# A change to a kernel

A Trainium2 kernel in raw Bass. Each change is traced through the code before it is run; then its result is given, and at the end why.

## The inputs

The reference program's inputs, by name, type and shape:

~~~text
dense_ctx: float32 [512, 16]
ids: int32 [512, 32]
tbl_0: float32 [1250, 32]
tbl_1: float32 [12500, 32]
tbl_2: float32 [1250, 32]
tbl_3: float32 [1000, 32]
tbl_4: float32 [125000, 32]
tbl_5: float32 [1000, 32]
tbl_6: float32 [12500, 32]
tbl_7: float32 [1250, 32]
tbl_8: float32 [12500, 32]
tbl_9: float32 [12500, 32]
tbl_10: float32 [1000, 32]
tbl_11: float32 [1250, 32]
tbl_12: float32 [125000, 32]
tbl_13: float32 [12500, 32]
tbl_14: float32 [125000, 32]
tbl_15: float32 [1000, 32]
tbl_16: float32 [125000, 32]
tbl_17: float32 [1250, 32]
tbl_18: float32 [12500, 32]
tbl_19: float32 [125000, 32]
tbl_20: float32 [125000, 32]
tbl_21: float32 [12500, 32]
tbl_22: float32 [1000, 32]
tbl_23: float32 [1250, 32]
tbl_24: float32 [125000, 32]
tbl_25: float32 [1250, 32]
tbl_26: float32 [1250, 32]
tbl_27: float32 [1250, 32]
tbl_28: float32 [1250, 32]
tbl_29: float32 [1000, 32]
tbl_30: float32 [1000, 32]
tbl_31: float32 [1000, 32]
W_top1: float32 [272, 512]
b_top1: float32 [512]
W_top2: float32 [512, 256]
b_top2: float32 [256]
W_top3: float32 [256, 1]
L0_rec_filter_0: float32 [1, 1024, 128]
L0_rec_filter_1: float32 [1, 4096, 128]
~~~

## The kernel

This version passes the check below. Lines that stand in the diff are not repeated here, as marked.

~~~python
from contextlib import ExitStack
import concourse.bass as bass
from concourse import mybir
ALU = mybir.AluOpType
ACT = mybir.ActivationFunctionType
F32 = mybir.dt.float32
F32R = mybir.dt.float32r
I32 = mybir.dt.int32
P = 128
N_IN_FLIGHT = 4
def cin_tower(nc, dense_ctx, ids, tables, W_top1, b_top1, W_top2, b_top2, W_top3,
              filter_0, filter_1, eye, fold_scale, out):
    B, D_CTX = dense_ctx.shape
    F = ids.shape[1]
    D = tables[0].shape[1]
    N = filter_0.shape[2]
    H1 = W_top1.shape[1]
    H2 = W_top2.shape[1]
    BT = B // P
    DC = 4
    C = DC * P
    CPB = D // DC
    CHUNKS = BT * CPB
    ROWS = F + 16
    KT = 4
    J = N // 32
    G = F // 4
    GS = G // 2
# ... lines 29 to 34 stand in the diff
    xt = nc.dram_tensor("xt_scratch", (CHUNKS, ROWS, C), F32).ap()
    w0_mm = nc.dram_tensor("w0_second_index_twice", (F, 2 * F, N), F32).ap()
    w0_hh = nc.dram_tensor("w0_first_index_twice", (2 * F, F, N), F32).ap()
    CH = ROWS * C
    with ExitStack() as ctx:
        def sb(name, shape, dt=F32):
            return ctx.enter_context(nc.sbuf_tensor(name, shape, dt))
        def psum(name, shape):
            return ctx.enter_context(nc.psum_tensor(name, shape, F32))
        def sem(name):
            return ctx.enter_context(nc.semaphore(name))
# ... lines 46 to 52 stand in the diff
        idx = sb("idx", [P, F], I32)
        emb = sb("emb", [P, F * D])
        emb_sorted = sb("emb_sorted", [P, CPB, F * DC])
        xt_stage = sb("xt_stage", [P, CPB, P])
        xa = sb("xa", [P, 2, G, C])
        xb = sb("xb", [P, KT, C])
        xm = sb("xm", [P, C])
        x16 = sb("x16", [3 * F, 2, C])
        prev = sb("prev", [P, 2, C])
        prev_rep = sb("prev_rep", [P, 2, J, C])
        relu1 = sb("relu1", [P, 2, C])
        hi = sb("hi", [P, R, 2, C], F32R)
        lo = sb("lo", [P, R, 2, C], F32R)
        whole = sb("whole", [P, R, 2, C])
        small = sb("small", [3 * F, C])
        small_split = sb("small_split", [3 * F, C], F32R)
        w1_raw = sb("w1_raw", [P, J, GS, N])
        w1_hi = sb("w1_hi", [P, J, GS, N], F32R)
        w1_lo = sb("w1_lo", [P, J, GS, N], F32R)
        w1_whole = sb("w1_whole", [P, J, G - GS, N])
        w0_a = sb("w0_a", [P, KT, N])
        w0_b = sb("w0_b", [P, KT, N])
        w0_hi = sb("w0_hi", [P, KT, N], F32R)
        w0_lo = sb("w0_lo", [P, KT, N], F32R)
        w16 = sb("w16", [3 * F, N])
        w16_split = sb("w16_split", [3 * F, N], F32R)
        sum0 = sb("sum0", [P, C])
        sum1 = sb("sum1", [P, C])
        half_sum = sb("half_sum", [P, 2, 2 * P])
        pooled0 = sb("pooled0", [P, BT, P])
        pooled1 = sb("pooled1", [P, BT + 1, P])
        ctx_in = sb("ctx_in", [P, BT, D_CTX])
        ctx_t = sb("ctx_t", [D_CTX, B])
        wt1_sb = sb("wt1_sb", [P, 2, H1])
        wt1_ctx = sb("wt1_ctx", [D_CTX, H1])
        wt2_sb = sb("wt2_sb", [P, H1 // P, H2])
        wt3_sb = sb("wt3_sb", [P, H2 // P])
        bt1_sb = sb("bt1_sb", [P, H1 // P])
        bt2_sb = sb("bt2_sb", [P, H2 // P])
# ... lines 92 to 97 stand in the diff
        w0_loaded = sem("w0_loaded")
        w1_loaded = sem("w1_loaded")
        tower_loaded = sem("tower_loaded")
# ... lines 101 to 112 stand in the diff
        product_ready = sem("product_ready")
        hi_ready = sem("hi_ready")
        lo_ready = sem("lo_ready")
        split_used = sem("split_used")
        small_ready = sem("small_ready")
        small_hi_ready = sem("small_hi_ready")
        small_lo_ready = sem("small_lo_ready")
        whole_ready = sem("whole_ready")
        whole_free = sem("whole_free")
        l0_done = sem("l0_done")
        l0_evacuated = sem("l0_evacuated")
        l1_cleared = sem("l1_cleared")
        l1_evacuated = sem("l1_evacuated")
        summed0 = sem("summed0")
        summed1 = sem("summed1")
        folded0 = sem("folded0")
        folded1 = sem("folded1")
        ctx_turned = sem("ctx_turned")
        ctx_ready = sem("ctx_ready")
        tower_mm = sem("tower_mm")
        tower_relu = sem("tower_relu")
        y_ready = sem("y_ready")
        y_written = sem("y_written")
# ... lines 136 to 148 stand in the diff
        def dram(tensor, offset, dims):
            return bass.AP(tensor.tensor, offset, dims)
        block = ctx.enter_context(nc.Block())
        @block.sync
        def _(sp):
            sp.dma_start(idx[:], ids[0:P, :]).then_inc(ids_loaded, 16)
            sp.dma_start(identity[:], eye).then_inc(consts_loaded, 16)
            sp.dma_start(halves[:], fold_scale).then_inc(consts_loaded, 16)
            sp.dma_start(ctx_in[:], dense_ctx.rearrange("(t p) f -> p t f", p=P)).then_inc(consts_loaded, 16)
            for j in range(J):
                for g in range(G):
                    dst = w1_raw[:, j, g, :] if g < GS else w1_whole[:, j, g - GS, :]
                    src = dram(filter_1, (g * N + 32 * j) * N, [[N, 32], [G * N * N, 4], [1, N]])
                    sp.dma_start(dst, src).then_inc(w1_loaded, 16)
            def work_out(x):
                return sp.snap(sp.to_reg(x))
# ... lines 165 to 185 stand in the diff
            def replicate_prev(q):
                for j in range(J):
# ... lines 188 to 203 stand in the diff
                    c_plus_2, prev_copies = value(c + 2), value(J * c + 1)
                    wholes, wholes_after = value(L1_PAIRS * c + 1), value(L1_PAIRS * (c + 1))
                    products_after = value(split_base(c) + L1_PAIRS)
                    if not last:
                        sp.wait_ge(small_ready, c_plus_2)
                        load_l0(next_but_one)
                    if not (last and par):
                        sp.wait_ge(l0_evacuated, c_plus_2)
                        sp.wait_ge(prev_in_psum, prev_copies)
                        sp.wait_ge(whole_ready, wholes)
                        replicate_prev(1 - par)
                    if not last:
# ... lines 216 to 235 stand in the diff
            def fold(which, total, summed, count, folded, before, dst):
                pool.wait_ge(summed, count)
                pool.tensor_tensor(half_sum[:, which, :], total[:, 0:2 * P], total[:, 2 * P:C],
                                   ALU.add).then_inc(folded, 1)
# ... lines 240 to 245 stand in the diff
                for k in range(L1_PAIRS):
                    j, g = k // (GS // 2), GS + 2 * (k % (GS // 2))
                    if k == 0:
                        pool.wait_ge(xa_loaded[par], 16 * (bt * (CPB // 2) + dg // 2 + 1))
                        pool.wait_ge(prev_replicated[par], 16 * J * (bt * (CPB // 2) + dg // 2 + 1))
                    pool.wait_ge(whole_free, L1_PAIRS * c + k + 1)
# ... lines 252 to 259 stand in the diff
                            pool.wait_ge(folded1, 2 * bt + 2)
                            pool.tensor_tensor(sum1[:], relu1[:, 0, :], relu1[:, 1, :], ALU.add).then_inc(summed1, 2)
                        else:
                            pool.wait_ge(summed1, c + 2)
                            pool.tensor_tensor(sum1[:], sum1[:], relu1[:, par, :], ALU.add).then_inc(summed1, 1)
                        if dg == 0:
                            fold(1, sum1, summed1, c + 3, folded1, 2 * bt, pooled1[:, bt, :])
                    if k == 5 and dg != CPB - 1:
                        pool.wait_ge(l0_evacuated, c + 2)
                        if dg == 0:
                            pool.wait_ge(folded0, 2 * bt + 1)
                            pool.tensor_tensor(sum0[:], prev[:, 0, :], prev[:, 1, :], ALU.add).then_inc(summed0, 2)
                        else:
                            pool.wait_ge(summed0, c + 2)
# ... lines 274 to 290 stand in the diff
                act.dma_start(dram(w0_mm, r * F * N, [[2 * F * N, F], [1, F * N]]),
                              dram(filter_0, 0, [[F * N, F], [1, F * N]])).then_inc(w0_doubled, 16)
                act.dma_start(dram(w0_hh, r * F * F * N, [[F * N, F], [1, F * N]]),
                              dram(filter_0, 0, [[F * N, F], [1, F * N]])).then_inc(w0_doubled, 16)
            act.wait_ge(w0_doubled, 64)
            act.dma_start(w0_a[:], dram(w0_mm, 0, [[(2 * F + 1) * N, F], [KT * N, 4], [1, KT * N]])).then_inc(
                w0_loaded, 16)
            for t in range(KT):
                act.dma_start(w0_b[:, t, :], dram(w0_hh, t * F * N, [[(F + 1) * N, F], [KT * F * N, 4], [1, N]])
                              ).then_inc(w0_loaded, 16)
            for r in range(3):
                act.dma_start(w16[F * r:F * (r + 1)], dram(w0_mm, 16 * N, [[(2 * F + 1) * N, F], [1, N]])).then_inc(
                    w0_loaded, 16)
            act.dma_start(wt1_sb[:], W_top1[0:2 * P, :].rearrange("(t p) n -> p t n", p=P)).then_inc(tower_loaded, 16)
            act.dma_start(wt1_ctx[:], W_top1[2 * N:2 * N + D_CTX, :]).then_inc(tower_loaded, 16)
            act.dma_start(wt2_sb[:], W_top2.rearrange("(t p) n -> p t n", p=P)).then_inc(tower_loaded, 16)
            with nc.allow_non_contiguous_dma(reason="a few hundred words, once"):
                act.dma_start(wt3_sb[:], W_top3.rearrange("(t p) n -> p (t n)", p=P)).then_inc(tower_loaded, 16)
                act.dma_start(bt1_sb[:], b_top1.rearrange("(t p) -> p t", p=P)).then_inc(tower_loaded, 16)
                act.dma_start(bt2_sb[:], b_top2.rearrange("(t p) -> p t", p=P)).then_inc(tower_loaded, 16)
            act.wait_ge(w0_loaded, 16 * (KT + 4))
            act.activation(w16_split[:], w16[:], ACT.Copy).then_inc(w_hi_ready, 1)
            act.wait_ge(w0_folded, 2)
            act.activation(w0_hi[:], w0_a[:], ACT.Copy).then_inc(w_hi_ready, 1)
            act.wait_ge(w1_loaded, 16 * J * G)
# ... lines 316 to 334 stand in the diff
            def small_high(c):
                act.wait_ge(small_ready, c + 1)
                act.activation(small_split[:], small[:], ACT.Copy).then_inc(small_hi_ready, 1)
# ... lines 338 to 356 stand in the diff
                    if k % 2 == 0:
                        j = k // 2 + 1
                        if j < J:
                            act.wait_ge(product_ready, base + k if k else base - L0_PAIRS)
                            act.activation(prev_ps[:, j % 2, :], prev_rep[:, par, j, :], ACT.Copy).then_inc(
                                prev_in_psum, 1)
                        elif not (last and par):
                            act.wait_ge(product_ready, base + k)
                            act.wait_ge(prev_replicated[1 - par], 16 * J * (it + 1 + par))
                            act.activation(prev_ps[:, 0, :], prev_rep[:, 1 - par, 0, :], ACT.Copy).then_inc(
                                prev_in_psum, 1)
                    act.wait_ge(split_used, base + k - R + 1)
                    split_high(base + k, b0 + k)
                    if k == 1:
                        act.wait_ge(l1_cleared, 1)
                        act.wait_ge(whole_free, L1_PAIRS * c + R)
                        act.wait_ge(summed1, c + 1)
                        act.activation(relu1[:, par, :], acc1[:], ACT.Relu).then_inc(l1_evacuated, 1)
# ... lines 375 to 390 stand in the diff
            act.wait_ge(summed1, CHUNKS + 1)
            act.activation(relu1[:, 0, :], acc1[:], ACT.Relu).then_inc(l1_evacuated, 1)
            act.wait_ge(tower_loaded, 16 * 6)
            for q in range(H1 // P):
# ... lines 395 to 402 stand in the diff
            act.activation(y, acc0[0:1, :], ACT.Copy).then_inc(y_ready, 1)
        @block.vector
        def _(dve):
            dve.memset(acc1[:], 0.0).then_inc(l1_cleared, 1)
            dve.wait_ge(consts_loaded, 48)
            dve.wait_ge(w0_loaded, 16 * (4 + KT))
            dve.tensor_tensor(w0_a[:], w0_a[:], w0_b[:], ALU.add).then_inc(w0_folded, 1)
            dve.wait_ge(w0_folded, 1)
            dve.tensor_scalar(w0_a[:, 0, :], w0_a[:, 0, :], halves[:, 0:1], None, ALU.mult).then_inc(w0_folded, 1)
            dve.wait_ge(w0_folded, 2)
            dve.wait_ge(w_hi_ready, 2)
            dve.tensor_tensor(w0_lo[:], w0_a[:], w0_hi[:].bitcast(F32), ALU.subtract).then_inc(w_lo_ready, 1)
            low_third = w16_split[2 * F:3 * F]
            dve.tensor_tensor(low_third, w16[2 * F:3 * F], low_third.bitcast(F32), ALU.subtract).then_inc(w_lo_ready, 1)
            dve.wait_ge(w_hi_ready, 3)
            dve.tensor_tensor(w1_lo[:], w1_raw[:], w1_hi[:].bitcast(F32), ALU.subtract).then_inc(w_lo_ready, 1)
            def low(n, slot):
# ... lines 420 to 447 stand in the diff
                pairs = L1_PAIRS if last else PAIRS
                dve.wait_ge(xa_loaded[par], 16 * (it + 1))
                for k in range(pairs):
                    dve.wait_ge(lo_ready, base + k - 1)
                    if k < L1_PAIRS:
                        j, g = k // 2, 2 * (k % 2)
                        if k % 2 == 0:
                            dve.wait_ge(prev_in_psum, J * c + j + 1)
                        dve.tensor_tensor(prod[:, (b0 + k) % 2], xa[:, par, g:g + 2, :],
                                          prev_ps[:, j % 2, None, :].to_broadcast([P, 2, C]),
# ... lines 458 to 464 stand in the diff
                        low(base + k - 1, b0 + k - 1)
                if not last:
                    dve.wait_ge(small_lo_ready, c + 2)
                    small_product()
                dve.wait_ge(split_used, base + pairs - R)
                low(base + pairs - 1, b0 + pairs - 1)
                if not last:
                    small_low(c + 2)
            with dve.Fori(0, CHUNKS // 2 - 1) as it:
                for par in range(2):
# ... lines 475 to 480 stand in the diff
            pe.wait_ge(consts_loaded, 48)
            for t in range(BT):
# ... lines 483 to 496 stand in the diff
                return pe.matmul(acc, w_lo, v_hi, start=False, stop=stop)
            def layer0(c, n, slot):
                for t in range(KT):
                    if t % 2 == 0:
                        pe.wait_ge(lo_ready, n + t // 2 + 1)
                    s = (slot + t // 2) % R
                    mm = three_passes(acc0[:], w0_hi[:, t, :], w0_lo[:, t, :], hi[:, s, t % 2, :],
                                      lo[:, s, t % 2, :], t == 0, False)
                    if t % 2 == 1:
# ... lines 506 to 517 stand in the diff
                for k in range(L1_PAIRS):
                    j, g = k // 2, 2 * (k % 2)
                    s = (b0 + k) % R
                    pe.wait_ge(lo_ready, base + k + 1)
                    for u in range(2):
                        mm = three_passes(acc1[:], w1_hi[:, j, g + u, :], w1_lo[:, j, g + u, :],
                                          hi[:, s, u, :], lo[:, s, u, :], k == 0 and u == 0, False)
                    mm.then_inc(split_used, 1)
                    pe.wait_ge(whole_ready, L1_PAIRS * c + k + 1)
                    for u in range(2):
# ... lines 528 to 559 stand in the diff
            mm.then_inc(tower_mm, 1)
def kernel(**inputs):
    import numpy as np
    import concourse.bacc as bacc
    from concourse.bass_utils import run_bass_kernel_spmd
    nc = bacc.Bacc("TRN2", target_bir_lowering=False, num_devices=1)
    arrays = {}
    def given(name, a):
        arrays[f"in_{name}"] = np.ascontiguousarray(a)
        a = arrays[f"in_{name}"]
        return nc.dram_tensor(f"in_{name}", a.shape, mybir.dt.from_np(a.dtype), kind="ExternalInput").ap()
    n_fields = inputs["ids"].shape[1]
    scale = np.ones((P, 1), np.float32)
    scale[::4] = 0.5
    args = [given("dense_ctx", inputs["dense_ctx"]), given("ids", inputs["ids"]),
            [given(f"tbl_{f}", inputs[f"tbl_{f}"]) for f in range(n_fields)]]
    args += [given(n, inputs[n]) for n in ("W_top1", "b_top1", "W_top2", "b_top2", "W_top3",
                                           "L0_rec_filter_0", "L0_rec_filter_1")]
    args += [given("eye", np.eye(P, dtype=np.float32)), given("fold_scale", scale)]
    y = nc.dram_tensor("y", (inputs["ids"].shape[0], 1), F32, kind="ExternalOutput").ap()
    cin_tower(nc, *args, y)
    r = run_bass_kernel_spmd(nc, [arrays], core_ids=[0])
    return r.results[0]["y"]
~~~

## The check

Each version is built for the chip and then run in the instruction-level simulator with its race detector on. The run must end, and the outputs must be finite and agree with the reference within bounds. A version can fail by a data race, a semaphore race, a deadlock, NaN or inf, wrong values, a read of memory that it has not written, or a refusal by the build. The simulator fills memory that was never written with NaN and refuses most reads of bytes that still belong to an earlier tile.

## Change 1, to the kernel above

~~~diff
--- before.py
+++ after.py
@@ -29,6 +29,7 @@
     L1_PAIRS = J * GS // 2
     L0_PAIRS = KT // 2
     PAIRS = L1_PAIRS + L0_PAIRS
+    EARLY = 3 * F // 4
     R = N_IN_FLIGHT
     assert (F, D, N, B % P) == (32, 32, 128, 0)
     assert (2 * PAIRS) % R == 0 and (2 * L0_PAIRS) % R == 0 and L1_PAIRS % R == 0
@@ -46,7 +47,6 @@
         acc0 = psum("acc0", [P, C])
         acc1 = psum("acc1", [P, C])
         prev_ps = psum("prev_ps", [P, 2, C])
-        turn_ps = prev_ps[:, 1, :]
         prod = psum("prod", [P, 2, 2, C])
         identity = sb("identity", [P, P])
         halves = sb("halves", [P, 1])
@@ -92,6 +92,9 @@
         h1 = xa[:, 0, 0:H1 // P, :]
         h2 = xa[:, 1, 0:H2 // P, :]
         y = small[0:1, :]
+        first_xb = prev_rep[:, 1]
+        first_xm = relu1[:, 1, :]
+        first_x16 = whole[0:3 * F, R - 1]
         ids_loaded = sem("ids_loaded")
         consts_loaded = sem("consts_loaded")
         w0_doubled = sem("w0_doubled")
@@ -101,12 +104,14 @@
         w0_folded = sem("w0_folded")
         w_hi_ready = sem("w_hi_ready")
         w_lo_ready = sem("w_lo_ready")
+        gathered_first = sem("gathered_first")
         gathered = sem("gathered")
         sorted_d = sem("sorted_d")
         transposed = sem("transposed")
         xt_staged = sem("xt_staged")
         xt_written = sem("xt_written")
         l0_loaded = sem("l0_loaded")
+        l0_chunk_1_loaded = sem("l0_chunk_1_loaded")
         xa_loaded = [sem(f"xa_loaded_{q}") for q in range(2)]
         prev_replicated = [sem(f"prev_replicated_{q}") for q in range(2)]
         prev_in_psum = sem("prev_in_psum")
@@ -136,13 +141,13 @@
         def split_base(c):
             return 2 * L0_PAIRS + PAIRS * c
         LAST_BASE = split_base(CHUNKS - 2) + L1_PAIRS
-        def loop_chunks(eng, body, prep, begin=None):
+        def loop_chunks(eng, body, begin=None):
             with eng.Fori(0, BT - 1) as bt:
                 if begin:
                     begin(bt + 1)
-                with eng.Fori(0, CPB // 2 - 1) as pair:
+                with eng.Fori(0, CPB // 2 - 2) as pair:
                     body(bt * (CPB // 2) + pair)
-                prep(bt + 1)
+                body(bt * (CPB // 2) + (CPB // 2 - 2), bt + 1)
                 body(bt * (CPB // 2) + (CPB // 2 - 1))
             with eng.Fori((BT - 1) * (CPB // 2), CHUNKS // 2 - 1) as half:
                 body(half)
@@ -165,21 +170,17 @@
             def load_ids(bt):
                 at = bt * (P * F) if isinstance(bt, int) else work_out(bt * (P * F))
                 sp.dma_start(idx[:], dram(ids, at, [[F, P], [1, F]])).then_inc(ids_loaded, 16)
-            def write_xt(bt):
-                value = int if isinstance(bt, int) else work_out
-                first = bt * (CPB * CH)
-                staged, written = value(2 * bt + 2), value(32 * bt + 32)
-                sp.wait_ge(xt_staged, staged)
-                sp.dma_start(dram(xt, first, [[P, P], [CH, CPB], [1, P]]), xt_stage[:]).then_inc(xt_written, 16)
-                sp.dma_start(dram(xt, first + F * C, [[P, 64], [CH, CPB], [1, P]]),
-                             xt_stage[0:64]).then_inc(xt_written, 16)
-                sp.wait_ge(xt_written, written)
-            def load_l0(at):
-                sp.dma_start(xb[:], dram(xt, at, [[C, F], [KT * C, 4], [1, KT * C]])).then_inc(l0_loaded, 16)
-                sp.dma_start(xm[:], dram(xt, at, [[C, F], [0, 4], [1, C]])).then_inc(l0_loaded, 16)
-                for r in range(3):
-                    sp.dma_start(x16[F * r:F * (r + 1)], dram(xt, at, [[C, F], [16 * C, 2], [1, C]])
-                                 ).then_inc(l0_loaded, 16)
+            def write_xt(first, half):
+                at = first + half * (CPB // 2 * CH)
+                part = xt_stage[:, CPB // 2 * half:CPB // 2 * (half + 1), :]
+                sp.dma_start(dram(xt, at, [[P, P], [CH, CPB // 2], [1, P]]), part).then_inc(xt_written, 16)
+                sp.dma_start(dram(xt, at + F * C, [[P, 64], [CH, CPB // 2], [1, P]]), part[0:64]).then_inc(xt_written, 16)
+            def load_l0(at, x_b=xb[:], x_m=xm[:], x_16=x16[:], done=l0_loaded):
+                sp.dma_start(x_b, dram(xt, at, [[C, F], [KT * C, 4], [1, KT * C]])).then_inc(done, 16)
+                sp.dma_start(x_m, dram(xt, at, [[C, F], [0, 4], [1, C]])).then_inc(done, 16)
+                for s in range(2):
+                    sp.dma_start(x_16[:, s, :], dram(xt, at + 16 * C * s, [[0, 3], [C, F], [1, C]])).then_inc(
+                        done, 16)
             def load_xa(at, q):
                 sp.dma_start(xa[:, q], dram(xt, at, [[0, 32], [G * C, 4], [1, G * C]])).then_inc(
                     xa_loaded[q], 16)
@@ -188,16 +189,22 @@
                     part = prev[32 * j:32 * (j + 1), q, :]
                     src = bass.AP(part.tensor, part.offset, [list(part.ap[0]), [0, 4], [1, C]])
                     sp.dma_start(prev_rep[:, q, j, :], src).then_inc(prev_replicated[q], 16)
-            write_xt(0)
+            sp.wait_ge(xt_staged, 1)
+            write_xt(0, 0)
+            sp.wait_ge(xt_written, 32)
             load_l0(0)
+            load_l0(CH, first_xb, first_xm, first_x16, l0_chunk_1_loaded)
             load_xa(0, 0)
-            sp.wait_ge(small_ready, 1)
-            load_l0(CH)
+            sp.wait_ge(xt_staged, 2)
+            write_xt(0, 1)
             load_xa(CH, 1)
             sp.wait_ge(l0_evacuated, 1)
             replicate_prev(0)
-            def two_chunks(it, last=False):
+            def two_chunks(it, next_bt=None, last=False):
                 value = int if last else work_out
+                if next_bt is not None:
+                    first = next_bt * (CPB * CH)
+                    staged, written = value(2 * next_bt + 2), value(64 * next_bt + 64)
                 for par in range(2):
                     c = 2 * it + par
                     next_but_one = (c + 2) * CH
@@ -216,20 +223,26 @@
                         sp.wait_ge(product_ready, products_after)
                         sp.wait_ge(whole_ready, wholes_after)
                         load_xa(next_but_one, par)
-            loop_chunks(sp, two_chunks, write_xt, load_ids)
+                if next_bt is not None:
+                    sp.wait_ge(xt_staged, staged)
+                    write_xt(first, 0)
+                    write_xt(first, 1)
+                    sp.wait_ge(xt_written, written)
+            loop_chunks(sp, two_chunks, load_ids)
             two_chunks(CHUNKS // 2 - 1, last=True)
             sp.wait_ge(y_ready, 1)
             sp.dma_start(out.rearrange("b o -> o b"), y).then_inc(y_written, 16)
             sp.wait_ge(y_written, 16)
         @block.gpsimd
         def _(pool):
-            def gather(fields):
+            def gather(fields, done=gathered):
                 for f in fields:
                     pool.indirect_dma_start(
                         emb[:, D * f:D * (f + 1)], None, tables[f],
-                        bass.IndirectOffsetOnAxis(ap=idx[:, f:f + 1], axis=0)).then_inc(gathered, 16)
+                        bass.IndirectOffsetOnAxis(ap=idx[:, f:f + 1], axis=0)).then_inc(done, 16)
             pool.wait_ge(ids_loaded, 16)
-            gather(range(F))
+            gather(range(EARLY), gathered_first)
+            gather(range(EARLY, F))
             pool.memset(sum0[:], 0.0).then_inc(summed0, 1)
             pool.memset(half_sum[:, 0, :], 0.0).then_inc(folded0, 1)
             pool.memset(sum1[:], 0.0).then_inc(summed1, 2)
@@ -240,6 +253,7 @@
                 pool.wait_ge(folded, before + 1)
                 pool.tensor_tensor(dst, half_sum[:, which, 0:P], half_sum[:, which, P:2 * P],
                                    ALU.add).then_inc(folded, 1)
+            GATHER_STEPS = 4 * L1_PAIRS + L1_PAIRS // 2
             def chunk(bt, dg, gathers):
                 c = bt * CPB + dg
                 par = dg % 2
@@ -252,8 +266,9 @@
                     pool.tensor_tensor(
                         whole[:, k % R], xa[:, par, g:g + 2, :],
                         prev_rep[:, par, j, None, :].to_broadcast([P, 2, C]), ALU.mult).then_inc(whole_ready, 1)
-                    if gathers:
-                        gather(gathers[k * len(gathers) // L1_PAIRS:(k + 1) * len(gathers) // L1_PAIRS])
+                    if gathers and dg * L1_PAIRS + k < GATHER_STEPS:
+                        step = dg * L1_PAIRS + k
+                        gather(range(F * step // GATHER_STEPS, F * (step + 1) // GATHER_STEPS))
                     if k == 2 and dg != 1:
                         pool.wait_ge(l1_evacuated, c + 1)
                         if dg == 2:
@@ -274,17 +289,14 @@
                             pool.tensor_tensor(sum0[:], sum0[:], prev[:, 1 - par, :], ALU.add).then_inc(summed0, 1)
                         if dg == CPB - 2:
                             fold(0, sum0, summed0, c + 3, folded0, 2 * bt + 1, pooled0[:, bt, :])
+            pool.wait_ge(small_ready, 2)
             with pool.Fori(0, BT - 1) as bt:
                 pool.wait_ge(ids_loaded, 16 * (bt + 2))
-                pool.wait_ge(sorted_d, bt + 1)
+                pool.wait_ge(sorted_d, bt + 2)
                 for dg in range(CPB):
-                    chunk(bt, dg, range(F * dg // (CPB - 2), F * (dg + 1) // (CPB - 2)) if dg < CPB - 2 else None)
+                    chunk(bt, dg, True)
             for dg in range(CPB):
-                chunk(BT - 1, dg, None)
-            pool.wait_ge(l1_evacuated, CHUNKS + 1)
-            pool.wait_ge(summed1, CHUNKS + 2)
-            pool.tensor_tensor(sum1[:], sum1[:], relu1[:, 0, :], ALU.add).then_inc(summed1, 1)
-            fold(1, sum1, summed1, CHUNKS + 3, folded1, 2 * BT, pooled1[:, BT, :])
+                chunk(BT - 1, dg, False)
         @block.scalar
         def _(act):
             for r in range(2):
@@ -316,19 +328,12 @@
             act.activation(w1_hi[:], w1_raw[:], ACT.Copy).then_inc(w_hi_ready, 1)
             act.wait_ge(ctx_turned, 1)
             act.activation(ctx_t[:], acc0[0:D_CTX, :], ACT.Copy).then_inc(ctx_ready, 1)
-            def stage_xt(bt):
-                act.wait_ge(gathered, 16 * F * (bt + 1))
-                if not isinstance(bt, int):
-                    act.wait_ge(transposed, 2 * bt)
-                act.activation(emb_sorted[:].rearrange("b g (h d) -> b g h d", h=F),
-                               emb[:].rearrange("b (h g d) -> b g h d", h=F, g=CPB),
+            def sort_d(fields):
+                act.activation(emb_sorted[:, :, DC * fields.start:DC * fields.stop].rearrange("b g (h d) -> b g h d", d=DC),
+                               emb[:, D * fields.start:D * fields.stop].rearrange("b (h g d) -> b g h d", g=CPB, d=DC),
                                ACT.Copy).then_inc(sorted_d, 1)
-                for half in range(2):
-                    act.wait_ge(transposed, 2 * bt + half + 1)
-                    if half == 0 and not isinstance(bt, int):
-                        act.wait_ge(xt_written, 32 * bt)
-                    act.activation(xt_stage[:, 4 * half:4 * half + 4, :], turn_ps, ACT.Copy).then_inc(xt_staged, 1)
-                act.wait_ge(xt_staged, 2 * bt + 2)
+            def stage_xt(half, src):
+                act.activation(xt_stage[:, 4 * half:4 * half + 4, :], src, ACT.Copy).then_inc(xt_staged, 1)
             def split_high(n, slot):
                 act.wait_ge(product_ready, n + 1)
                 act.activation(hi[:, slot % R], prod[:, slot % 2], ACT.Copy).then_inc(hi_ready, 1)
@@ -338,19 +343,25 @@
             def relu_l0(c, q):
                 act.wait_ge(l0_done, c + 1)
                 act.activation(prev[:, q, :], acc0[:], ACT.Relu).then_inc(l0_evacuated, 1)
-            stage_xt(0)
-            for c in range(2):
-                if c == 1:
-                    act.wait_ge(small_lo_ready, 1)
-                    act.wait_ge(l0_done, 1)
-                for k in range(L0_PAIRS):
-                    split_high(L0_PAIRS * c + k, L0_PAIRS * c + k)
-                small_high(c)
-                if c == 0:
-                    relu_l0(0, 0)
+            act.wait_ge(gathered_first, 16 * EARLY)
+            sort_d(slice(0, EARLY))
+            act.wait_ge(gathered, 16 * (F - EARLY))
+            sort_d(slice(EARLY, F))
+            for half in range(2):
+                act.wait_ge(transposed, half + 1)
+                stage_xt(half, prod[:, half, 0, :])
+            split_high(0, 0)
+            split_high(1, 1)
+            small_high(0)
+            split_high(2, 2)
+            relu_l0(0, 0)
+            split_high(3, 3)
+            act.wait_ge(small_lo_ready, 1)
+            act.wait_ge(l0_done, 1)
+            small_high(1)
             act.wait_ge(prev_replicated[0], 16 * J)
             act.activation(prev_ps[:, 0, :], prev_rep[:, 0, 0, :], ACT.Copy).then_inc(prev_in_psum, 1)
-            def chunk(it, par, base, last):
+            def chunk(it, par, base, last, next_bt=None):
                 c = 2 * it + par
                 b0 = PAIRS * par if not last else (PAIRS * 0 if par == 0 else L1_PAIRS)
                 for k in range(L1_PAIRS):
@@ -375,16 +386,27 @@
                     if k == 3 and not (last and par):
                         act.wait_ge(summed0, c + 1)
                         relu_l0(c + 1, 1 - par)
+                    if k == 2 and next_bt is not None:
+                        act.wait_ge(gathered, 16 * F * next_bt + 16 * (F - EARLY))
+                        act.wait_ge(transposed, 2 * next_bt)
+                        sort_d(slice(0, F))
+                    if k == 6 and next_bt is not None:
+                        act.wait_ge(transposed, 2 * next_bt + 1)
+                        act.wait_ge(xt_written, 64 * next_bt)
+                        stage_xt(0, acc0[:])
                 if not last:
                     for k in range(L1_PAIRS, PAIRS):
                         act.wait_ge(split_used, base + k - R + 1)
                         split_high(base + k, b0 + k)
+                        if k == L1_PAIRS and next_bt is not None:
+                            act.wait_ge(transposed, 2 * next_bt + 2)
+                            stage_xt(1, acc0[:])
                     act.wait_ge(l0_done, c + 2)
                     small_high(c + 2)
-            def two_chunks(it):
+            def two_chunks(it, next_bt=None):
                 for par in range(2):
-                    chunk(it, par, split_base(2 * it + par), False)
-            loop_chunks(act, two_chunks, stage_xt)
+                    chunk(it, par, split_base(2 * it + par), False, next_bt if par else None)
+            loop_chunks(act, two_chunks)
             chunk(CHUNKS // 2 - 1, 0, split_base(CHUNKS - 2), True)
             chunk(CHUNKS // 2 - 1, 1, LAST_BASE, True)
             act.wait_ge(whole_free, L1_PAIRS * CHUNKS + R)
@@ -395,8 +417,8 @@
                 act.wait_ge(tower_mm, q + 1)
                 act.activation(h1[:, q, :], prod[:, q // 2, q % 2, :], ACT.Relu,
                                bias=bt1_sb[:, q:q + 1]).then_inc(tower_relu, 1)
+            act.wait_ge(tower_mm, H1 // P + H2 // P)
             for q in range(H2 // P):
-                act.wait_ge(tower_mm, H1 // P + q + 1)
                 act.activation(h2[:, q, :], prev_ps[:, q, :], ACT.Relu,
                                bias=bt2_sb[:, q:q + 1]).then_inc(tower_relu, 1)
             act.wait_ge(tower_mm, H1 // P + H2 // P + 1)
@@ -420,28 +442,33 @@
                 dve.wait_ge(hi_ready, n + 1)
                 dve.tensor_tensor(lo[:, slot % R], prod[:, slot % 2], hi[:, slot % R].bitcast(F32),
                                   ALU.subtract).then_inc(lo_ready, 1)
-            def product_l0(t, slot):
-                dve.tensor_tensor(prod[:, slot % 2], xb[:, 2 * t:2 * t + 2, :],
-                                  xm[:, None, :].to_broadcast([P, 2, C]), ALU.mult).then_inc(product_ready, 1)
-            def small_product():
-                dve.tensor_tensor(small[:], x16[:, 0, :], x16[:, 1, :], ALU.mult).then_inc(small_ready, 1)
+            def product_l0(t, slot, x_b=xb[:], x_m=xm[:]):
+                dve.tensor_tensor(prod[:, slot % 2], x_b[:, 2 * t:2 * t + 2, :],
+                                  x_m[:, None, :].to_broadcast([P, 2, C]), ALU.mult).then_inc(product_ready, 1)
+            def small_product(x_16=x16[:]):
+                dve.tensor_tensor(small[:], x_16[:, 0, :], x_16[:, 1, :], ALU.mult).then_inc(small_ready, 1)
             def small_low(c):
                 dve.wait_ge(small_hi_ready, c + 1)
                 low_third = small_split[F:2 * F]
                 dve.tensor_tensor(low_third, small[F:2 * F], low_third.bitcast(F32),
                                   ALU.subtract).then_inc(small_lo_ready, 1)
-            for c in range(2):
-                n = L0_PAIRS * c
-                dve.wait_ge(l0_loaded, 80 * (c + 1))
-                if c:
-                    dve.wait_ge(lo_ready, n)
-                    dve.wait_ge(small_lo_ready, 1)
-                product_l0(0, n)
-                product_l0(1, n + 1)
-                small_product()
-                low(n, n)
-                low(n + 1, n + 1)
-                small_low(c)
+            dve.wait_ge(xt_staged, 2)
+            dve.wait_ge(l0_loaded, 64)
+            product_l0(0, 0)
+            product_l0(1, 1)
+            small_product()
+            low(0, 0)
+            low(1, 1)
+            small_low(0)
+            dve.wait_ge(l0_chunk_1_loaded, 64)
+            dve.wait_ge(lo_ready, 2)
+            product_l0(0, 2, first_xb, first_xm)
+            product_l0(1, 3, first_xb, first_xm)
+            dve.wait_ge(small_lo_ready, 1)
+            small_product(first_x16)
+            low(2, 2)
+            low(3, 3)
+            small_low(1)
             def chunk(it, par, base, last):
                 c = 2 * it + par
                 b0 = PAIRS * par if not last else (PAIRS * 0 if par == 0 else L1_PAIRS)
@@ -458,7 +485,7 @@
                                           ALU.mult).then_inc(product_ready, 1)
                     else:
                         if k == L1_PAIRS:
-                            dve.wait_ge(l0_loaded, 80 * (c + 3))
+                            dve.wait_ge(l0_loaded, 64 * (c + 2))
                         product_l0(k - L1_PAIRS, b0 + k)
                     if k:
                         dve.wait_ge(split_used, base + k - R)
@@ -475,6 +502,14 @@
                     chunk(it, par, split_base(2 * it + par), False)
             chunk(CHUNKS // 2 - 1, 0, split_base(CHUNKS - 2), True)
             chunk(CHUNKS // 2 - 1, 1, LAST_BASE, True)
+            dve.wait_ge(l1_evacuated, CHUNKS + 1)
+            dve.wait_ge(summed1, CHUNKS + 2)
+            dve.tensor_tensor(sum1[:], sum1[:], relu1[:, 0, :], ALU.add).then_inc(summed1, 1)
+            dve.wait_ge(summed1, CHUNKS + 3)
+            dve.tensor_tensor(half_sum[:, 1, :], sum1[:, 0:2 * P], sum1[:, 2 * P:C], ALU.add).then_inc(folded1, 1)
+            dve.wait_ge(folded1, 2 * BT + 1)
+            dve.tensor_tensor(pooled1[:, BT, :], half_sum[:, 1, 0:P], half_sum[:, 1, P:2 * P],
+                              ALU.add).then_inc(folded1, 1)
         @block.tensor
         def _(pe):
             pe.sem_inc(whole_free, R)
@@ -483,14 +518,10 @@
                 turn = pe.transpose(acc0[0:D_CTX, P * t:P * (t + 1)], ctx_in[:, t, :], identity[:])
             turn.then_inc(ctx_turned, 1)
             pe.wait_ge(ctx_ready, 1)
-            def transpose_x(bt):
-                pe.wait_ge(sorted_d, bt + 1)
-                for half in range(2):
-                    if half == 1:
-                        pe.wait_ge(xt_staged, 2 * bt + 1)
-                    for q in range(4):
-                        turn = pe.transpose(turn_ps[:, P * q:P * (q + 1)], emb_sorted[:, 4 * half + q, :], identity[:])
-                    turn.then_inc(transposed, 1)
+            def transpose_x(dst, half):
+                for q in range(4):
+                    turn = pe.transpose(dst[:, P * q:P * (q + 1)], emb_sorted[:, 4 * half + q, :], identity[:])
+                turn.then_inc(transposed, 1)
             def three_passes(acc, w_hi, w_lo, v_hi, v_lo, start, stop):
                 pe.matmul(acc, w_hi, v_hi, start=start, stop=False)
                 pe.matmul(acc, w_hi, v_lo, start=False, stop=False)
@@ -506,12 +537,14 @@
                         mm.then_inc(split_used, 1)
                 pe.wait_ge(small_lo_ready, c + 1)
                 pe.matmul(acc0[:], w16_split[:], small_split[:], start=False, stop=True).then_inc(l0_done, 1)
-            transpose_x(0)
+            pe.wait_ge(sorted_d, 2)
+            for half in range(2):
+                transpose_x(prod[:, half, 0, :], half)
             pe.wait_ge(w_lo_ready, 3)
             layer0(0, 0, 0)
             pe.wait_ge(l0_evacuated, 1)
             layer0(1, L0_PAIRS, L0_PAIRS)
-            def chunk(it, par, base, last):
+            def chunk(it, par, base, last, next_bt=None):
                 c = 2 * it + par
                 b0 = PAIRS * par if not last else (PAIRS * 0 if par == 0 else L1_PAIRS)
                 pe.wait_ge(l1_evacuated, c + 1)
@@ -528,32 +561,40 @@
                         mm = pe.matmul(acc1[:], w1_whole[:, j, g + u, :], whole[:, k % R, u, :],
                                        start=False, stop=k == L1_PAIRS - 1 and u == 1)
                     mm.then_inc(whole_free, 1)
+                    if k == 1 and next_bt is not None:
+                        pe.wait_ge(l0_evacuated, c + 2)
+                        pe.wait_ge(sorted_d, next_bt + 2)
+                        transpose_x(acc0, 0)
+                    if k == 4 and next_bt is not None:
+                        pe.wait_ge(xt_staged, 2 * next_bt + 1)
+                        transpose_x(acc0, 1)
                 if not last:
                     pe.wait_ge(l0_evacuated, c + 2)
+                    if next_bt is not None:
+                        pe.wait_ge(xt_staged, 2 * next_bt + 2)
                     layer0(c + 2, base + L1_PAIRS, b0 + L1_PAIRS)
-            def two_chunks(it):
+            def two_chunks(it, next_bt=None):
                 for par in range(2):
-                    chunk(it, par, split_base(2 * it + par), False)
-            def prep(bt):
-                pe.wait_ge(product_ready, split_base(bt * CPB) + (L1_PAIRS - 3 * PAIRS))
-                transpose_x(bt)
-            loop_chunks(pe, two_chunks, prep)
+                    chunk(it, par, split_base(2 * it + par), False, next_bt if par else None)
+            loop_chunks(pe, two_chunks)
             chunk(CHUNKS // 2 - 1, 0, split_base(CHUNKS - 2), True)
             chunk(CHUNKS // 2 - 1, 1, LAST_BASE, True)
             pe.wait_ge(tower_loaded, 16 * 6)
+            pe.wait_ge(folded0, 2 * BT + 1)
+            for q in range(H1 // P):
+                pe.matmul(prod[:, q // 2, q % 2, :], wt1_sb[:, 0, P * q:P * (q + 1)], pooled0[:], start=True, stop=False)
+                pe.matmul(prod[:, q // 2, q % 2, :], wt1_ctx[:, P * q:P * (q + 1)], ctx_t[:], start=False, stop=False)
             pe.wait_ge(folded1, 2 * BT + 2)
             for q in range(H1 // P):
-                cols = slice(P * q, P * (q + 1))
-                a = prod[:, q // 2, q % 2, :]
-                pe.matmul(a, wt1_sb[:, 0, cols], pooled0[:], start=True, stop=False)
-                pe.matmul(a, wt1_ctx[:, cols], ctx_t[:], start=False, stop=False)
-                pe.matmul(a, wt1_sb[:, 1, cols], pooled1[:, 1:BT + 1, :], start=False, stop=True).then_inc(tower_mm, 1)
-            for q in range(H2 // P):
-                for t in range(H1 // P):
-                    pe.wait_ge(tower_relu, t + 1)
+                pe.matmul(prod[:, q // 2, q % 2, :], wt1_sb[:, 1, P * q:P * (q + 1)], pooled1[:, 1:BT + 1, :],
+                          start=False, stop=True).then_inc(tower_mm, 1)
+            for t in range(H1 // P):
+                pe.wait_ge(tower_relu, t + 1)
+                for q in range(H2 // P):
                     mm = pe.matmul(prev_ps[:, q, :], wt2_sb[:, t, P * q:P * (q + 1)], h1[:, t, :],
                                    start=t == 0, stop=t == H1 // P - 1)
-                mm.then_inc(tower_mm, 1)
+                    if t == H1 // P - 1:
+                        mm.then_inc(tower_mm, 1)
             for t in range(H2 // P):
                 pe.wait_ge(tower_relu, H1 // P + t + 1)
                 mm = pe.matmul(acc0[0:1, :], wt3_sb[:, t:t + 1], h2[:, t, :], start=t == 0, stop=t == H2 // P - 1)
~~~

### Trace

**Step 1. Hunks in order.**
- EARLY = 24 is added.
- `turn_ps` is removed (bank 1 of `prev_ps`).
- The aliases `first_xb`, `first_xm` and `first_x16` are laid over `prev_rep[:, 1]`, `relu1[:, 1]` and `whole[0:96, 3]`.
- The semaphores `gathered_first` and `l0_chunk_1_loaded` are added.
- `loop_chunks` drops `prep`; pair 2 of each batch tile but the last receives `next_bt`.
- SP: `write_xt` covers half the chunks per call, `load_l0` takes four DMAs, and the start and `two_chunks` are rewritten.
- Pool: the first gathers are split, later gathers run over 36 steps, and the last `sum1` fold is removed.
- ACT: `sort_d` and `stage_xt` are split; staging reads `prod` at the start and `acc0` later.
- DVE: a new start, the `l0_loaded` counts, and the last fold.
- PE: transposes go into `prod` or `acc0`; tower matmuls are reordered.

Sizes: C = 512, CPB = 8, L1_PAIRS = 8, PAIRS = 10, R = 4. The context turn fills `acc0` with B columns, so B is at most 512. Four batch tiles are used below where a number is needed.

**Step 2. The aliases.** `first_xb` has shape [128, 4, 512], like `xb`; `first_x16` is [96, 2, 512].
- Are their bytes overwritten early? `prev_rep[:, 1]` is next written by `replicate_prev(1)` behind `l0_evacuated` 2. That comes after `l0_done` 2, which needs `lo_ready` 4 and so both chunk 1 products.
- `relu1[:, 1]` is written at chunk 1, k = 1, after ACT took `product_ready` 4.
- `whole` slot 3 is written by Pool at k = 3, behind the new `pool.wait_ge(small_ready, 2)`. That line closes it.

**Step 3. L0 load counts.** Each `load_l0` adds 4 * 16 = 64.
- Chunk 0 brings `l0_loaded` to 64, and chunk 1 counts on its own semaphore.
- Chunk c + 2 is met by `64 * (c + 2)`: 128 at c = 0, 192 at c = 1.
- The chunk 2 load waits on `small_ready` 2, so it cannot supply part of the first 64.
- The source `[[0, 3], [C, F], [1, C]]` has 3 * 32 * 512 elements, as does the [96, 512] destination. A repeated source is allowed.

**Step 4. Writes of `xt` at the start.** SP issues, in order:
- `write_xt(0, 0)`: chunks 0 to 3, `xt_written` +32;
- `sp.wait_ge(xt_written, 32)`;
- loads of chunks 0 and 1, and `load_xa(0, 0)`;
- `sp.wait_ge(xt_staged, 2)` and `write_xt(0, 1)`: `at` = 4 * CH, so chunks 4 to 7, `xt_written` toward 64;
- `load_xa(CH, 1)`, `sp.wait_ge(l0_evacuated, 1)`, `replicate_prev(0)`.

The first loads read only chunks 0 and 1, which the wait for 32 covers. No wait for 64 follows the second pair here. Question: does a later one precede the first read of chunk 4?

**Step 5. Loop trips on SP.**
- bt = 0, pair 0: c = 0 and 1 load chunks 2 and 3, in the first half.
- Pair 1: c = 2 has `next_but_one` = 4 * CH. It waits on `small_ready` 4 and calls `load_l0(4 * CH)`, which reads DRAM that `write_xt(0, 1)` writes. Later in that trip `load_xa` reads the same chunk. c = 3 does so for chunk 5.
- Pair 2 receives `next_bt` = 1 and loads chunks 6 and 7 first. Only then does it reach `sp.wait_ge(xt_written, written)` with written = 128.

So SP's first wait above 32 comes after all four chunks of the second half were read.

**Step 6. Could another engine carry the order?** The only other wait on this semaphore is ACT's `act.wait_ge(xt_written, 64 * next_bt)`, at k = 6 of the odd chunk of pair 2, c = 5. That is later than SP's issue at c = 2.
- `small_ready` 4 depends on loads of chunks 0 to 3 and on DVE work, none of which waits for the second write.
- `l0_evacuated`, `prev_in_psum`, `whole_ready` and `product_ready` lead back to the same loads.
- `xa_loaded[1]` comes from a DMA issued after the write, on the same queue. The Trainium skill's DMA page says completion is not FIFO per issuing engine, and that a DMA reading what an earlier DMA wrote must wait on the earlier one's completion semaphore.

Nothing orders the write of chunks 4 to 7 before their loads. In time the gap is several chunks of compute, so the values would probably be right; the ordering is still missing.

**Step 7. Later batch tiles.** For `next_bt` = 1 both halves are written and 128 is awaited at the end of pair 2; pair 3 then loads chunks 8 and 9. This is ordered, so the hole is in tile 0 only. ACT's reuse of `xt_stage` waits for 64, which is every earlier write.

**Step 8. PSUM for the transposes.** At the start PE writes `prod[:, half, 0]`, ACT copies it after `transposed` 1 and 2, and DVE waits `xt_staged` 2 before its first product. In chunk 5, PE waits `l0_evacuated` 7 before touching `acc0`, `xt_staged` 2 * next_bt + 1 before the second half, and + 2 before `layer0`. No two engines share the bank unordered.

**Step 9. Possible cycle in chunk 5.**
- PE after k = 1 needs ACT's k = 2 sort and k = 3 relu; ACT there needs `split_used` up to base + 0, already given.
- PE after k = 4 needs ACT's k = 6 copy, for which `split_high` needs base + 3, given by PE's k = 2.
- ACT's second copy needs `split_used` base + 5, given by PE's k = 4 before its transposes.
- The gathers end at chunk 4, k = 3 (step 35), ahead of the sort.

No cycle appears.

**Step 10. Gathers and tail.** The early 24 count on `gathered_first`, the other 8 reach 128 on `gathered`, and tile 1 reaches 16 * 32 + 128, as ACT waits. Pool overwrites `emb` only after `sorted_d` bt + 2. The final DVE adds wait on `l1_evacuated`, `summed1` and `folded1` in turn. The early tower matmuls into `prod` follow PE's waits for every `lo_ready`, so DVE and ACT have finished reading it.

**Step 11. Weighing.** One fault stands: `write_xt(0, 1)` is never awaited before chunks 4 to 7 are loaded from `xt`. It is a DRAM write followed by an unordered read, present on every schedule, and is met first at `load_l0(4 * CH)`. The forecast is that the race detector reports a data race on `xt_scratch`.

Verdict before the run: it fails with a data race (chance of passing: 7 in 100).

### Result

The version passed the check.

## Why change 1 passed

A near version failed with a semaphore race:

~~~text
SemaphoreRace: Activation (I-1428) waits for semaphore $109 gathered >= 384, which can be met by Pool (I-599) (incremented it to 16), Pool (I-602) (incremented it to 32), Pool (I-605) (incremented it to 48), Pool (I-608) (incremented it to 64), Pool (I-611) (incremented it to 80), Pool (I-614) (incremented it to 96), Pool (I-617) (incremented it to 112), Pool (I-620) (incremented it to 128), Pool (I-623) (incremented it to 144), Pool (I-626) (incremented it to 160), Pool (I-629) (incremented it to 176), Pool (I-632) (incremented it to 192), Pool (I-635) (incremented it to 208), Pool (I-638) (incremented it to 224), Pool (I-641) (incremented it to 240), Pool (I-644) (incremented it to 256), P [cut]
~~~

From that version to this one (the hunks that bear on the fault; 6 others are left out):

~~~diff
--- before.py
+++ after.py
@@ -30,4 +30,5 @@
     L0_PAIRS = KT // 2
     PAIRS = L1_PAIRS + L0_PAIRS
+    EARLY = 3 * F // 4
     R = N_IN_FLIGHT
     assert (F, D, N, B % P) == (32, 32, 128, 0)
@@ -104,4 +105,5 @@
         w_hi_ready = sem("w_hi_ready")
         w_lo_ready = sem("w_lo_ready")
+        gathered_first = sem("gathered_first")
         gathered = sem("gathered")
         sorted_d = sem("sorted_d")
@@ -233,11 +236,12 @@
         @block.gpsimd
         def _(pool):
-            def gather(fields):
+            def gather(fields, done=gathered):
                 for f in fields:
                     pool.indirect_dma_start(
                         emb[:, D * f:D * (f + 1)], None, tables[f],
-                        bass.IndirectOffsetOnAxis(ap=idx[:, f:f + 1], axis=0)).then_inc(gathered, 16)
+                        bass.IndirectOffsetOnAxis(ap=idx[:, f:f + 1], axis=0)).then_inc(done, 16)
             pool.wait_ge(ids_loaded, 16)
-            gather(range(F))
+            gather(range(EARLY), gathered_first)
+            gather(range(EARLY, F))
             pool.memset(sum0[:], 0.0).then_inc(summed0, 1)
             pool.memset(half_sum[:, 0, :], 0.0).then_inc(folded0, 1)
@@ -340,7 +344,8 @@
                 act.wait_ge(l0_done, c + 1)
                 act.activation(prev[:, q, :], acc0[:], ACT.Relu).then_inc(l0_evacuated, 1)
-            for fields in (slice(0, 3 * F // 4), slice(3 * F // 4, F)):
-                act.wait_ge(gathered, 16 * fields.stop)
-                sort_d(fields)
+            act.wait_ge(gathered_first, 16 * EARLY)
+            sort_d(slice(0, EARLY))
+            act.wait_ge(gathered, 16 * (F - EARLY))
+            sort_d(slice(EARLY, F))
             for half in range(2):
                 act.wait_ge(transposed, half + 1)
@@ -383,5 +388,5 @@
                         relu_l0(c + 1, 1 - par)
                     if k == 2 and next_bt is not None:
-                        act.wait_ge(gathered, 16 * F * (next_bt + 1))
+                        act.wait_ge(gathered, 16 * F * next_bt + 16 * (F - EARLY))
                         act.wait_ge(transposed, 2 * next_bt)
                         sort_d(slice(0, F))
~~~

The near version put all 32 gathers on `gathered` and let ACT wait for `16 * fields.stop`, 384, before sorting fields 0 to 23. Eight more gathers were in flight on that semaphore, so their increments could make up the count while one of the first 24 was still landing. The message names this wait, `gathered >= 384`, and lists Pool increments that can meet it. The DMA page warns of the same thing for DMAs that share one semaphore.

Here `gather(range(EARLY), gathered_first)` gives the first 24 a semaphore whose full total is 24 * 16 = 384. The other eight total 8 * 16 = 128 on `gathered`. Tile 1 adds 512, and `16 * F * next_bt + 16 * (F - EARLY)` is 640, the full total again. Pool starts the next tile's gathers only after `sorted_d` reaches bt + 2, so no later increment can fill in.

The race forecast at `load_l0(4 * CH)` is likely closed by `load_xa(CH, 1)`, issued after `write_xt(0, 1)`. Chunk 1 on DVE and Pool waits for its full count, and SP waits for their work at c = 1 before it loads chunk 4. The run does not say which edge the detector used.

On a chip. No chip run of this version is shown, and a pass in the simulator leaves that open.

The trace in hindsight. Step 6 went wrong. It dismissed `xa_loaded[1]` by quoting that completion is not FIFO, and said the other waits "lead back to the same loads". The same page passage says each engine's semaphore increment lands only after every earlier write from that engine. Its counterexample is a later k = 1 DMA after a k = 16 one.

The sizes here were not checked: the `write_xt` parts have outer dims 128 and 64, and `load_xa` has 32 against 128, so k = 16 by the page's rule. A full `xa_loaded[1]` therefore covers both earlier writes. SP at c = 1 waits `whole_ready` 9 and later `product_ready` for chunk 1, and both need that load. At c = 2 the read of chunk 4 is thus ordered. "Nothing orders" in step 6 is false, and so are the "hole" of step 7 and the "unordered read" of step 11 that rest on it. It remains true that no wait on `xt_written` covers this write before chunks 4 to 7 are loaded.

Step 10 recounted the gathers correctly but did not ask why they needed two semaphores.

To carry over. When a change moves a DMA write away from its direct wait, check whether a later DMA on the same queue, whose full count is awaited, uses all the same engines. When it splits a batch of gathers, check that every increment a wait does not count is ordered after that wait or after the increments it counts.
